# A change to a kernel

A Trainium2 kernel in raw Bass. Each change is traced through the code before it is run; then its result is given, and at the end why.

## The inputs

From the reference program:

~~~python
kernel_name = 'mk_conv_seq_d4_conv_nchw64_r4_9de1a8'
~~~

The reference program's inputs, by name, type and shape:

~~~text
x: float32 [8, 16, 64, 64]
L0_conv_ln_w: float32 [16]
L0_conv_ln_b: float32 [16]
L0_conv_w01: float32 [16, 1, 1, 7]
L0_conv_b01: float32 [16]
L0_conv_w11: float32 [16, 1, 1, 11]
L0_conv_b11: float32 [16]
L0_conv_w21: float32 [16, 1, 1, 21]
L0_conv_b21: float32 [16]
L0_conv_w02: float32 [16, 1, 7, 1]
L0_conv_b02: float32 [16]
L0_conv_w12: float32 [16, 1, 11, 1]
L0_conv_b12: float32 [16]
L0_conv_w22: float32 [16, 1, 21, 1]
L0_conv_b22: float32 [16]
L0_conv_proj_w: float32 [16, 16]
L0_conv_proj_b: float32 [16]
L1_conv_gauss_kernel: float32 [9, 9]
L1_conv_w1: float32 [16, 32]
L1_conv_b1: float32 [32]
L1_conv_w2: float32 [32, 1]
L1_conv_b2: float32 [1]
L2_conv_shift1: float32 [1, 16, 1, 1]
L2_conv_shift2: float32 [1, 16, 1, 1]
L2_conv_weight: float32 [16, 16, 3, 3]
L2_conv_w1: float32 [1, 16, 1, 1]
L2_conv_gamma: float32 [16]
L2_conv_beta: float32 [16]
L2_conv_running_mean: float32 [16]
L2_conv_running_var: float32 [16]
L3_conv_gauss_kernel: float32 [9, 9]
L3_conv_w1: float32 [16, 32]
L3_conv_b1: float32 [32]
L3_conv_w2: float32 [32, 1]
L3_conv_b2: float32 [1]
~~~

## The kernel

This version passes the check below. Parts that the changes do not touch are left out, as marked.

~~~python
from contextlib import ExitStack
import numpy as np
import concourse.bass as bass
from concourse import mybir
F32 = mybir.dt.float32
F32R = mybir.dt.float32r
ALU = mybir.AluOpType
ACT = mybir.ActivationFunctionType
P = 128
B, C, H, W = 8, 16, 64, 64
HEADS = 8
CP = C // HEADS
PIX = H * W
BANK = 512
ROWS = BANK // W
CHUNKS = PIX // BANK
PXT = PIX // P
KW = (21, 11, 7)
CENTRE = KW[0] // 2
BAND = H + W - 1
KG = 9
R = KG // 2
BLK = 8
PADDED = H + 2 * R
CB = W // BLK
RB = H // BLK
QC = 2 * BLK
HIDDEN = 32
HALF = B // 2
OFF_BAND = -1e34
TAPS = 9
LN_EPS = 1e-5
L2_EPS_SQ = 1e-24
NORM_EPS = 1e-5
VECS = ["ln_w", "ln_b", "proj_b", "shift1", "shift2", "gamma", "beta", "mean", "var", "w1",
        "g1_b1", "g1_b2", "g3_b1", "g3_b2"]
VEC = {name: i for i, name in enumerate(VECS)}
def spread(ap, shape):
    return ap.broadcast_to(list(shape))
def build(nc, d, band, out):
    keep = ExitStack()
    with keep:
        def sb(stack, name, shape):
            return stack.enter_context(nc.sbuf_tensor(name, shape, F32))
        def sem(name):
            return keep.enter_context(nc.semaphore(name))
        ident = sb(keep, "ident", [P, P])
        vec = sb(keep, "vec", [P, len(VECS)])
        pad_a = sb(keep, "pad_a", [P, PADDED, PADDED])
        ps = keep.enter_context(nc.psum_tensor("ps", [P, 8, BANK], F32))
        later = {}
        for name, shape in (("gmask", [P, 2, P]), ("outblk", [P, 2, 64]), ("hot", [P, 32]),
                            ("g1_gband", [P, 2, P]), ("g1_w1", [P, 2, P]), ("g1_w2", [P, 2, 32]),
                            ("g3_gband", [P, 2, P]), ("g3_w1", [P, 2, P]), ("g3_w2", [P, 2, 32]),
                            ("c_weight", [P, TAPS * P])):
            later[name] = (sb(keep, name, shape), sem(name + "_in"))
        with ExitStack() as l0:
            x0 = sb(l0, "x0", [P, PIX])
            xrow = sb(l0, "xrow", [P, HEADS, B, H])
            xcol = sb(l0, "xcol", [P, HEADS, B, W])
            toep = sb(l0, "toep", [P, 2, C, P])
            onehot = sb(l0, "onehot", [P, 8, 32])
            rn = sb(l0, "rn", [P, HEADS * 16])
            beta = sb(l0, "beta_o", [P, 2])
            projblk = sb(l0, "projblk", [P, P])
            const_in = sem("const_in")
            x_again = sem("x_again")
            with ExitStack() as ln:
                l0_norm(nc, sem, lambda n, s: sb(ln, n, s), d, ident, vec, pad_a, ps, x0,
                        xrow, xcol, toep, onehot, beta, projblk, const_in, later, band, x_again)
            o1c = sb(l0, "o1c", [P, HEADS, B, W])
            o2r = sb(l0, "o2r", [P, HEADS, B, H])
            with ExitStack() as cv:
                l0_conv(nc, sem, lambda n, s: sb(cv, n, s), ident, onehot, ps, xrow, xcol, toep, projblk,
                        beta, o1c, o2r, rn)
# ... lines 76 to 82 stand in the diff
                l0_attention(nc, sem, lambda n, s: sb(hd, n, s), ident, ps,
                             xrow, o1c, xcol, o2r, rn, attn_c, attn_r, after)
        pad_b = sb(keep, "pad_b", [P, PADDED, PADDED])
        norm = sb(keep, "norm", [P, 2])
        wb = keep.enter_context(nc.sbuf_tensor("wb", [P, TAPS, P], F32R))
        with ExitStack() as g:
            negative = sb(g, "negative", [P, TAPS * P])
            raw, raw_in = later["c_weight"]
            wb_ready = sem("wb_ready")
            blur(nc, sem, lambda n, s: sb(g, "g1_" + n, s), "g1", later, ident, vec, ps, pad_a, norm, pad_b, None, None,
                 beside=lambda dve: binary_weights(dve, raw, negative, wb, raw_in, wb_ready))
        with ExitStack() as c:
            binconv(nc, sem, lambda n, s: sb(c, n, s),
                    lambda n, s: c.enter_context(nc.sbuf_tensor(n, s, F32R)), vec, ps, wb, norm, pad_a, pad_b)
        with ExitStack() as g:
            blur(nc, sem, lambda n, s: sb(g, "g3_" + n, s), "g3", later, ident, vec, ps, pad_b, norm, None,
                 pad_a[:].rearrange("p h w -> p (h w)"), out)
def turned_view(lay):
    return lay[:].rearrange("p n b h -> p (n b h)").rearrange("p (m i) -> p m i", i=32)
def l0_norm(nc, sem, sb, d, ident, vec, pad_a, ps, x0, xrow, xcol, toep, onehot, beta,
            projblk, const_in, later, band, x_again):
    centre = sb("centre", [P, P])
    meansel = sb("meansel", [P, 32])
    var_row = sb("var_row", [P, 2 * BANK])
    taps = sb("taps", [2 * C, len(KW), BAND])
    windows = sb("windows", [P, 2, C, W])
    mask = sb("mask", [P, 2, 2])
    nb = len(KW) * C + 1
    bias_lhs = sb("bias_lhs", [nb, 2])
    bias_rhs = sb("bias_rhs", [nb, P])
    xc = sb("xc", [P, PIX])
    sq = sb("sq", [P, PIX])
    var = sb("var", [P, PXT * B])
    std = sb("std", [P, PXT * B])
    rstd = sb("rstd", [P, PXT, B])
    wide = sb("wide", [P, PXT, CP, B, HEADS])
    x_in = [sem(f"x_in{j}") for j in range(4)]
    centre_in = sem("centre_in")
    centred = sem("centred")
    xc_copied = sem("xc_copied")
    squared = sem("squared")
    bias_mm = sem("bias_mm")
    bias_read = sem("bias_read")
    zeroed = sem("zeroed")
    taps_in = sem("taps_in")
    taps_summed = sem("taps_summed")
    band_out = sem("band_out")
    windows_in = sem("windows_in")
    toep_ready = sem("toep_ready")
    var_mm = sem("var_mm")
    var_out = [sem(f"var_out{a}") for a in range(2)]
    var_turned = sem("var_turned")
    eps_added = sem("eps_added")
    rooted = sem("rooted")
    rstd_ready = sem("rstd_ready")
    rstd_wide = [sem(f"rstd_wide{cp}") for cp in range(CP)]
    rstd_spread = sem("rstd_spread")
    scaled = sem("scaled")
    normed = sem("normed")
    turned = sem("turned")
    evac_v = sem("evac_v")
    evac_s = sem("evac_s")
    CONSTS = 8
    with nc.Block() as block:
        @block.sync
        def _(sp):
            xv = d["x"].rearrange("b (n cp) h w -> cp b n (h w)", cp=CP)
            sp.dma_start(centre[:], d["centre"]).then_inc(centre_in, 16)
            for j in range(4):
                cols = slice(j * PIX // 4, (j + 1) * PIX // 4)
                for cp in range(CP):
                    sp.dma_start(x0[64 * cp:64 * cp + 64, cols],
                                 xv[cp].rearrange("b n f -> (b n) f")[:, cols]).then_inc(x_in[j], 16)
            sp.wait_ge(taps_summed, 2)
            sp.dma_start(band, taps[:, 0, :]).then_inc(band_out, 16)
            sp.wait_ge(band_out, 16)
            for t in range(2):
                for k in range(2):
                    src = bass.AP(tensor=band.tensor, offset=t * C * BAND, ap=[[1, W], [BAND, C], [1, W]])
                    part = slice(64 * k, 64 * k + 64) if t == 0 else slice(k, P, 2)
                    sp.dma_start(windows[part, t], src).then_inc(windows_in, 16)
            for name, (t, arrived) in later.items():
                sp.dma_start(t[:], d[name]).then_inc(arrived, 16)
            sp.wait_ge(centred, CHUNKS)
            sp.dma_start(x0[:], d["x"].rearrange("b c h w -> (b c) (h w)")).then_inc(x_again, 16)
        @block.gpsimd
        def _(pool):
# ... lines 170 to 172 left out
            pool.tensor_tensor(toep[:, 0].rearrange("p c (k w) -> p c k w", k=2),
                               spread(windows[:, 0, :, ::-1].unsqueeze(2), [P, C, 2, W]),
                               spread(mask[:, 0].unsqueeze(1).unsqueeze(3), [P, C, 2, W]), ALU.mult)\
# ... lines 176 to 181 left out
        def _(pe):
            pe.wait_ge(centre_in, 16)
            for j in range(CHUNKS):
                if j % 2 == 0:
                    pe.wait_ge(x_in[j // 2], 32)
                pe.matmul(ps[:, j, :], centre[:], x0[:, j * BANK:(j + 1) * BANK],
# ... lines 188 to 191 left out
            for a in range(2):
                pe.wait_ge(xc_copied, 6 + a)
                for q in range(4):
                    pe.wait_ge(squared, 4 * a + q + 1)
                    mm = pe.matmul(ps[32 * q:32 * q + 32, 5 + a, :], meansel[:],
                                   sq[:, BANK * (4 * a + q):BANK * (4 * a + q + 1)], start=True, stop=True)
                mm.then_inc(var_mm, 1)
            for a in range(2):
                pe.wait_ge(xc_copied, 1 + a)
                pe.wait_ge(var_out[a], 1)
                for c in range(4):
                    tr = pe.transpose(ps[:, a, P * c:P * c + P], var_row[:, BANK * a + P * c:BANK * a + P * c + P],
                                      ident[:])
                tr.then_inc(var_turned, 1)
            pe.wait_ge(bias_read, 1)
            for t in range(PXT):
                if t % 4 == 0:
                    for cp in range(CP):
                        pe.wait_ge(rstd_wide[cp], t // 4 + 1)
                tr = pe.transpose(ps[:, t // 4, P * (t % 4):P * (t % 4) + P],
                                  wide[:, t].rearrange("p c b n -> p (c b n)"), ident[:])
                if t % 4 == 3:
                    tr.then_inc(rstd_spread, 1)
            for base, lines in ((0, sq[:].rearrange("p (i m) -> p i m", m=P)),
                                (CHUNKS, sq[:].rearrange("p (m i) -> p i m", m=P))):
                for g in range(CHUNKS):
# ... lines 218 to 221 left out
                    for i in range(4):
                        tr = pe.transpose(ps[:, g, P * i:P * i + P], lines[:, 4 * g + i], ident[:])
                    tr.then_inc(turned, 1)
# ... lines 225 to 228 left out
        def widen(copy, j, cp):
            tiles = slice(4 * j, 4 * j + 4)
            copy(wide[:, tiles, cp], spread(rstd[:, tiles, :].unsqueeze(3), [P, 4, B, HEADS]))\
                .then_inc(rstd_wide[cp], 1)
        @block.scalar
        def _(act):
            act.dma_start(taps[:], d["taps"]).then_inc(taps_in, 16)
            for t, name in ((meansel, "meansel"), (ident, "ident"), (vec, "vec"), (bias_lhs, "bias_lhs"),
# ... lines 237 to 239 left out
            for j in range(CHUNKS):
# ... lines 241 to 248 left out
            for j in range(CHUNKS):
                widen(act.copy, j, 1)
            for j in range(CHUNKS):
                act.wait_ge(scaled, j + 1)
                act.activation(sq[:, j * BANK:(j + 1) * BANK], xc[:, j * BANK:(j + 1) * BANK],
                               ACT.Identity, bias=vec[:, VEC["ln_b"]:VEC["ln_b"] + 1],
                               scale=vec[:, VEC["ln_w"]:VEC["ln_w"] + 1]).then_inc(normed, 1)
            for lay, base in ((xrow, 0), (xcol, CHUNKS)):
                for g in range(1, CHUNKS, 2):
                    act.wait_ge(turned, base + g + 1)
                    act.copy(turned_out(lay, g), turned_in(g)).then_inc(evac_s, 1)
        @block.vector
        def _(dve):
            dve.wait_ge(taps_in, 16)
            for k in (1, 2):
                if k == 2:
                    dve.wait_ge(taps_summed, 1)
                dve.tensor_tensor(taps[:, 0], taps[:, 0], taps[:, k], ALU.add).then_inc(taps_summed, 1)
            for j in range(CHUNKS):
# ... lines 268 to 273 left out
            for a in range(2):
                dve.wait_ge(var_turned, a + 1)
                tiles = ps[:, a, :].rearrange("p (c q m) -> p q c m", c=4, q=4)[:, :, :, 0:B]
                dve.tensor_scalar(var[:].rearrange("p (a q c b) -> p a q c b", a=2, q=4, c=4)[:, a], tiles,
                                  LN_EPS, None, ALU.add).then_inc(eps_added, 1)
# ... lines 279 to 281 left out
            for j in range(CHUNKS):
                widen(dve.tensor_copy, j, 0)
            for j in range(CHUNKS):
# ... lines 285 to 287 left out
            for lay, base in ((xrow, 0), (xcol, CHUNKS)):
                for g in range(0, CHUNKS, 2):
                    dve.wait_ge(turned, base + g + 1)
                    dve.tensor_copy(turned_out(lay, g), turned_in(g)).then_inc(evac_v, 1)
def l0_conv(nc, sem, sb, ident, onehot, ps, xrow, xcol, toep, projblk, beta, o1c, o2r, rn):
    img = [sb(f"conv_img{t}", [P, H, W]) for t in range(2)]
    biased = sb("biased", [P, 4, BANK])
    sqs = sb("sqs", [P, HEADS, BANK])
    sums = sb("norm_sums", [P, BANK])
    nsq = sb("nsq", [P, HEADS, 4, HALF])
    root = sb("root", [P, HEADS * 16])
# ... lines 299 to 318 left out
    JOBS = 2 * CHUNKS
    TENSORS = ((xrow, 1, 0, 0), (o1c, 2, 0, 1), (xcol, 3, 1, 0), (o2r, 0, 1, 1))
    SUM_BANK, NORM_BANK = 6, 7
    STRIP = 16
    ON_POOL = (2, 5, 7)
    def lines(t, inner, strip, side):
        across, along = slice(STRIP * strip, STRIP * strip + STRIP), slice(32 * side, 32 * side + 32)
# ... lines 326 to 328 left out
    def wait_evacuated(eng, j, on_v, on_s):
        eng.wait_ge(on_v, j // 2 + 1)
        if j > 0:
            eng.wait_ge(on_s, (j + 1) // 2)
    with nc.Block() as block:
        @block.tensor
        def _(pe):
            for j in range(JOBS):
                t, n = divmod(j, HEADS)
                if j >= 4:
                    wait_evacuated(pe, j - 4, conv_v, conv_s)
                for cp in range(CP):
                    mm = pe.matmul(ps[:, j % 4, 256 * cp:256 * cp + 256], toep[:, t, CP * n + cp, :],
                                   channels(t, n)[:, cp], start=True, stop=True)
                mm.then_inc(conv_mm, 1)
            for j in range(JOBS):
                t, g = divmod(j, CHUNKS)
                if g == 0:
                    wait_evacuated(pe, (t + 1) * HEADS - 1, conv_v, conv_s)
# ... lines 348 to 351 left out
                for i in range(4):
                    mm = pe.transpose(ps[:, j % 4, P * i:P * i + P], turned_view(lay[t])[:, :, 4 * g + i], ident[:])
                mm.then_inc(turn_mm, 1)
            def norm_sums(i, half):
                heads = range(4 * half, 4 * half + 4)
                pe.wait_ge(squared_p, len(ON_POOL) * i + sum(m <= heads[-1] for m in ON_POOL))
                pe.wait_ge(squared_s, (HEADS - len(ON_POOL)) * i + sum(m not in ON_POOL for m in range(heads[-1] + 1)))
                for m in heads:
                    q = 32 * (m % 4)
                    mm = pe.matmul(ps[q:q + 32, SUM_BANK, :], onehot[:, 2 * TENSORS[i][1] + half, :], sqs[:, m, :],
                                   start=(i == 0 and half == 0), stop=(i == 3 and half == 1))
                mm.then_inc(summed, 1)
            for i, (_, _, t, inner) in enumerate(TENSORS):
                for g in range(CHUNKS):
                    j = CHUNKS * i + g
# ... lines 367 to 372 left out
                    strip, late = divmod(g, 2)
                    for cp in range(CP):
                        for side in range(2):
                            q = 64 * cp + 32 * side
                            mm = pe.matmul(ps[q:q + 32, j % 4, :],
                                           projblk[:, 64 * cp + 32 * late:64 * cp + 32 * late + 32],
                                           lines(t, inner, strip, side),
                                           start=True, stop=True)
                    mm.then_inc(proj_mm, 1)
# ... lines 382 to 386 left out
            for k in range(4):
                tr = pe.transpose(ps[:, NORM_BANK, P * k:P * k + P], sums[:, P * k:P * k + P], ident[:])
            tr.then_inc(nsq_mm, 1)
        @block.gpsimd
        def _(pool):
            for i in range(len(TENSORS)):
                pool.wait_ge(proj_out, CHUNKS * (i + 1))
# ... lines 394 to 398 left out
        def evacuate(eng, copy, odd, on_conv, on_turn):
            for j in range(odd, JOBS, 2):
                t, n = divmod(j, HEADS)
                eng.wait_ge(conv_mm, j + 1)
                copy(channels(t, n), ps[:, j % 4, :].rearrange("p (c b i) -> p c b i", c=CP, b=B))\
                    .then_inc(on_conv, 1)
            for j in range(odd, JOBS, 2):
                t, g = divmod(j, CHUNKS)
                eng.wait_ge(turn_mm, j + 1)
# ... lines 408 to 414 left out
        def _(act):
            def act_square(i, m):
                act.wait_ge(proj_out, CHUNKS * (i + 1))
# ... lines 418 to 422 left out
            for i, (_, _, t, _) in enumerate(TENSORS):
                for g in range(CHUNKS):
                    j = CHUNKS * i + g
# ... lines 426 to 428 left out
                    act.activation(biased[:, j % 4, :], ps[:, j % 4, :], ACT.Identity, bias=beta[:, t:t + 1],
                                   scale=1.0).then_inc(proj_biased, 1)
                    if i > 0 and g not in ON_POOL:
                        act_square(i - 1, g)
            for m in range(HEADS):
# ... lines 434 to 438 left out
        def _(dve):
            evacuate(dve, dve.tensor_copy, 0, conv_v, turn_v)
            for i, (dst, _, _, inner) in enumerate(TENSORS):
                for g in range(CHUNKS):
                    j = CHUNKS * i + g
                    strip, late = divmod(g, 2)
                    block = biased[:, j % 4, :].rearrange("p (a h q) -> p a h q", a=STRIP // 2, h=2) if inner == 0 else \
                        biased[:, j % 4, :].rearrange("p (a q h) -> p a h q", a=STRIP // 2, h=2)
                    dve.wait_ge(proj_biased, j + 1)
                    dve.transpose(dst[:, :, HALF * late:HALF * late + HALF, STRIP * strip:STRIP * strip + STRIP]
# ... lines 449 to 458 left out
def l0_attention(nc, sem, sb, ident, ps, o1r, o1c, o2c, o2r, rn, attn_c, attn_r, after):
    q1 = [sb(f"q1{s}", [P, B, H]) for s in range(2)]
    q2 = [sb(f"q2{s}", [P, B, W]) for s in range(2)]
    k1 = sb("k1", [P, B, H])
    k2 = sb("k2", [P, B, W])
# ... lines 464 to 466 left out
    V = H + 1
# ... lines 468 to 478 left out
    averaged = sem("averaged")
    attn_out = sem("attn_out")
    QUAD = [(64 * cp, 64 * cp + 64) for cp in range(CP)]
    NORM, SCORE, OUT = (0, 1), (2, 3), ((4, 5), (6, 7))
    def wait_apart(eng, semaphore, value):
        eng.wait_ge(semaphore, value)
        eng.nop(nofuse=True)
# ... lines 486 to 491 left out
    def spread_norms(pe, m, s, pair):
        if pair == 0:
            pe.wait_ge(rn_head, m + 1)
        for t in (2 * pair, 2 * pair + 1):
            if not (is0(m) and pair == 0):
                pe.wait_ge(unit, 4 * m + t - 1)
            for k in range(4):
                tr = pe.transpose(ps[:, NORM[t % 2], P * k:P * k + P],
                                  spread(rnh[s][:, 4 * t + k:4 * t + k + 1], [P, P]), ident[:])
            tr.then_inc(rn_spread, 1)
    def scores(pe, m, s):
        for t, (q, k) in enumerate(((q1[s], k1), (q2[s], k2))):
            pe.wait_ge(unit, 4 * m + 2 * t + 2)
            for b in range(B):
                for lo, hi in QUAD:
                    mm = pe.matmul(ps[lo:hi, SCORE[t], 64 * b:64 * b + 64], k[:, b, :], q[:, b, :],
                                   start=True, stop=True)
            mm.then_inc(score_mm, 1)
    def outputs(pe, m, s, t):
        wait_apart(pe, exped, 2 * m + t + 1)
        wait_apart(pe, v_head, 2 * m + t + 1)
        if not is0(m):
            wait_apart(pe, attn_out, 2 * m + t - 1)
        for first in range(2):
            for b0 in range(B // 2):
                for i, (b, bank) in enumerate(((b0, OUT[t][0]), (b0 + 4, OUT[t][1]))):
                    lo, hi = QUAD[first ^ i]
                    mm = pe.matmul(ps[lo:hi, bank, V * b0:V * b0 + V], e[t][lo:hi, b, :],
                                   v[s][t][lo:hi, b, :], start=True, stop=True)
        mm.then_inc(av_mm, 1)
    def pe_head(pe, m, s, more):
        scores(pe, m, s)
        for t in range(2):
            if more:
                spread_norms(pe, m + 1, 1 - s, t)
            outputs(pe, m, s, t)
    def values(act, m, s):
        for t, src in enumerate((o1c, o2r)):
            if not (isinstance(m, int) and m < 2):
                act.wait_ge(av_mm, 2 * (m - 2) + t + 1)
            act.copy(v[s][t][:, :, 0:H], head(src, m).rearrange("p (b h) -> p b h", b=B)).then_inc(v_head, 1)
    def act_head(act, m, s, more):
        for t in range(2):
            act.wait_ge(score_mm, 2 * m + t + 1)
            act.activation(flat(e[t]), ps[:, SCORE[t], :], ACT.Exp).then_inc(exped, 1)
        if more:
            values(act, m + 1, 1 - s)
    def normalise(dve, m, s, pair):
        dst = ((q1[s], k1), (q2[s], k2))[pair]
        src = ((o2r, o1r), (o1c, o2c))[pair]
        if not (isinstance(m, int) and m < 2):
            dve.wait_ge(attn_out, 2 * (m - 2) + 2)
        for i in range(2):
            t = 2 * pair + i
            dve.wait_ge(rn_spread, 4 * m + t + 1)
            dve.tensor_tensor(flat(dst[i]), head(src[i], m), ps[:, NORM[i], :], ALU.mult).then_inc(unit, 1)
    def finish(dve, m, s, t):
        sums = ps[:, OUT[t][0]:OUT[t][1] + 1, 0:HALF * V].rearrange("p k (b c) -> p k b c", c=V)
        dve.wait_ge(av_mm, 2 * m + t + 1)
        if not is0(m):
            dve.wait_ge(averaged, 2 * m + t - 1)
        dve.reciprocal(rz[t][:].rearrange("p (k b) -> p k b", k=2), sums[:, :, :, H]).then_inc(rz_ready, 1)
        dve.wait_ge(rz_ready, 2 * m + t + 1)
        if not is0(m):
            dve.wait_ge(attn_out, 2 * m + t - 1)
        dve.tensor_tensor(mean[t][:].rearrange("p (k b) h -> p k b h", k=2), sums[:, :, :, 0:H],
                          spread(rz[t][:].rearrange("p (k b) -> p k b", k=2).unsqueeze(3), [P, 2, HALF, H]),
                          ALU.mult).then_inc(averaged, 1)
        dve.wait_ge(averaged, 2 * m + t + 1)
        dst = (attn_c, attn_r)[t][:, :, bass.ds(m, 1), :].rearrange("p b o h -> p b (o h)")
        dve.tensor_tensor(dst, mean[t][:], (q2, q1)[t][s][:], ALU.add).then_inc(attn_out, 1)
    def dve_head(dve, m, s, more):
        for t in range(2):
            if more:
                normalise(dve, m + 1, 1 - s, t)
            finish(dve, m, s, t)
    def norms(pool, m, s):
        if not (isinstance(m, int) and m < 2):
            pool.wait_ge(rn_spread, 4 * (m - 1))
        pool.tensor_copy(rnh[s][:], rn[:, bass.ds(16 * m, 16)]).then_inc(rn_head, 1)
    def pool_head(pool, m, s, more):
        if more:
            norms(pool, m + 1, 1 - s)
    def heads_of(eng, head_steps):
        for m in range(2):
            head_steps(eng, m, m, True)
        with eng.Fori(0, 2) as i:
            for p in range(2):
                head_steps(eng, 2 * i + 2 + p, p, True)
        for m in range(HEADS - 2, HEADS):
            head_steps(eng, m, m % 2, m + 1 < HEADS)
# ... lines 583 to 588 stand in the diff
        def _(pe):
            for pair in range(2):
# ... lines 591 to 608 stand in the diff
            for s in range(2):
# ... lines 610 to 621 stand in the diff
    columns = attn_c[:].rearrange("p (q b) n w -> p q w (b n)", q=2)
    rows = attn_r[:].rearrange("p (q b) n h -> p q h (b n)", q=2)
    HALF_H, HALF_W, STRIP = H // 2, W // 2, 16
# ... lines 625 to 677 stand in the diff
        return sem_(f"{tag}_{name}")
    names = (tag + "_w1", tag + "_w2", tag + "_gband", "gmask", "hot")
    w1, w2, gband_in, gmask, hot = (later[name][0] for name in names)
    arrived = [later[name][1] for name in names]
    gband = sb("exponents", [P, 2, P])
    hid = [[sb(f"hid{s}{i}", [P, CB, BLK, BLK]) for i in range(2)] for s in range(2)]
    relu = sb("relu", [P, BANK])
    sm = [sb(f"sm{i}", [P, 4 * 4 * B]) for i in range(2)]
    scl = [sb(f"scl{i}", [P, 4, 4 * B]) for i in range(2)]
    diag = [[sb(f"diag{s}{h}", [P, 16, 32]) for h in range(2)] for s in range(2)]
    MX = C + 1
    xt = [sb(f"xt{g}", [P, CB, B, MX]) for g in range(RB + 1)]
    wgt = [[sb(f"wgt{s}{h}", [P, 2, 2, 2, 16, 32]) for h in range(2)] for s in range(2)]
    swung = [sb(f"swung{h}", [P, 16, 32]) for h in range(2)]
    rz = [sb(f"rzb{h}", [P, 16]) for h in range(2)]
    mix = sb("mix", [P, 16, 32])
    low = [sb(f"low{s}", [P, BANK]) for s in range(2)]
    stats = sb("stats", [P, RB, 6])
    mv = sb("mv", [P, 2])
    std = sb("stdb", [P, 2])
    shift = sb("shift", [P, 1])
    band_ready = sem("band_ready")
    ones_set = sem("ones_set")
    hid_mm = sem("hid_mm")
    hid_out = [sem(f"hid_out{i}") for i in range(2)]
    ks_mm = sem("ks_mm")
    relu_out = sem("relu_out")
    ks_turned = sem("ks_turned")
    small = sem("small")
    diag_ready = sem("diag_ready")
    staged = sem("staged")
    xt_mm = sem("xt_mm")
    xt_out_s = sem("xt_out_s")
    xt_out_v = sem("xt_out_v")
    logit = sem("logit")
    weight = sem("weight")
    blurred = sem("blurred")
    swung_out = sem("swung_out")
    rz_ready = sem("rz_ready")
    mixed = sem("mixed")
    low_ready = sem("low_ready")
    enhanced = sem("enhanced")
    stat = sem("stat")
    tail = sem("tail")
    rooted = sem("rooted")
    finished = [sem(f"finished{k}") for k in range(2)]
    stored = sem("stored")
    KS_BANK, XT_BANK, O_BANK = (4, 5), (6, 7), (6, 7)
    BATCH = 4
    XT_ON_ACT = 3
    def pixel_rows(r):
        return pad[:, BLK * r + R:BLK * r + R + BLK, R:R + W]
    def pair(n):
        return 2 * (n % 3)
    def pe_hidden(pe, r):
        if r >= 2:
            for i in range(2):
                pe.wait_ge(hid_out[i], r - 1)
        for i in range(2):
            part = slice(64 * i, 64 * i + 64)
            pe.matmul(ps[:, 2 * (r % 2) + i, :], w1[part, i, :],
                      pad[part, BLK * r + R:BLK * r + R + BLK, R:R + W], start=True, stop=True).then_inc(hid_mm, 1)
    def hid_in(r, i):
        return ps[:, 2 * (r % 2) + i, :].rearrange("p (r k c) -> p r k c", r=BLK, k=CB)
    def hid_to(r, i):
        return hid[r % 2][i][:].rearrange("p k r c -> p r k c")
    def act_hidden(act, r):
        act.wait_ge(hid_mm, 2 * r + 1)
        if r >= 2:
            act.wait_ge(ks_mm, r - 1)
        act.activation(hid_to(r, 0), hid_in(r, 0), ACT.Relu, bias=vec[:, VEC[tag + "_b1"]:VEC[tag + "_b1"] + 1],
                       scale=1.0).then_inc(hid_out[0], 1)
    def dve_hidden(dve, r):
        dve.wait_ge(hid_mm, 2 * r + 2)
        if r >= 2:
            dve.wait_ge(ks_mm, r - 1)
        dve.tensor_scalar(hid_to(r, 1), hid_in(r, 1), vec[:, VEC[tag + "_b1"]:VEC[tag + "_b1"] + 1], 0.0,
                          ALU.add, ALU.max).then_inc(hid_out[1], 1)
    def pe_ks(pe, r):
        for i in range(2):
            pe.wait_ge(hid_out[i], r + 1)
        for i in range(2):
            for k in range(4):
                px = hid[r % 2][i][:, 2 * k:2 * k + 2].rearrange("p t r c -> p (t r c)")
                mm = pe.matmul(ps[32 * k:32 * k + 32, KS_BANK[r // BATCH], P * (r % BATCH):P * (r % BATCH) + P],
                               w2[:, i, :], px, start=(i == 0), stop=(i == 1))
        mm.then_inc(ks_mm, 1)
    def dve_relu(dve, part):
        dve.wait_ge(ks_mm, BATCH * (part + 1))
        if part:
            dve.wait_ge(ks_turned, part)
        dve.tensor_scalar(relu[:], ps[:, KS_BANK[part], :], vec[:, VEC[tag + "_b2"]:VEC[tag + "_b2"] + 1],
                          0.0, ALU.add, ALU.max).then_inc(relu_out, 1)
    def pe_ks_turn(pe, part):
        pe.wait_ge(relu_out, part + 1)
        for k in range(BATCH):
            tr = pe.transpose(ps[:, KS_BANK[part], P * k:P * k + P], relu[:, P * k:P * k + P], ident[:])
        tr.then_inc(ks_turned, 1)
    def dve_small(dve, part):
        dve.wait_ge(ks_turned, part + 1)
        ks = ps[:, KS_BANK[part], :].rearrange("p (q m) -> p q m", m=32)[:, :, 0:B]
        dve.tensor_scalar(sm[0][:].rearrange("p (q b) -> p q b", b=B), ks, 20.0, 1.0, ALU.mult, ALU.add)\
            .then_inc(small, 1)
        dve.wait_ge(small, 3 * part + 1)
        dve.tensor_tensor(sm[1][:], sm[0][:], sm[0][:], ALU.mult).then_inc(small, 1)
        dve.wait_ge(small, 3 * part + 2)
        dve.reciprocal(scl[part][:].rearrange("p r q -> p (r q)"), sm[1][:]).then_inc(small, 1)
    def tile(g):
        spare = wgt[1][g // 4 % 2][:].rearrange("p t v u a n -> p (t v u a n)")
        return spare[:, 1024 * (g % 4):1024 * (g % 4) + 1024].rearrange("p (k r c) -> p k r c", k=CB, r=BLK)
    def pool_stage(pool, g):
        if g == 8:
            pool.wait_ge(xt_mm, 2)
        for odd in range(2):
            cols = pad[:, BLK * g:BLK * g + BLK, BLK * odd:BLK * odd + W]
            pool.tensor_copy(tile(g).rearrange("p (k o) r c -> p o k r c", o=2)[:, odd],
                             cols.rearrange("p r (k c) -> p k r c", c=QC)).then_inc(staged, 1)
    def xt_evacuated(eng, g, k):
        if k == 0 and g < XT_ON_ACT:
            eng.wait_ge(xt_out_s, g + 1)
        else:
            eng.wait_ge(xt_out_v, g + 1 if g < XT_ON_ACT else XT_ON_ACT + 2 * (g - XT_ON_ACT) + k + 1)
    def pe_xt(pe, g):
        pe.wait_ge(staged, 2 * g + 2)
        for k in range(2):
            if g > 0:
                xt_evacuated(pe, g - 1, k)
            for j in range(4):
                cb = 4 * k + j
                tr = pe.transpose(ps[:, XT_BANK[k], P * j:P * j + P],
                                  tile(g)[:, cb].rearrange("p r c -> p (r c)"), ident[:])
            tr.then_inc(xt_mm, 1)
    def xt_copy(eng, copy, g, k, done):
        eng.wait_ge(xt_mm, 2 * g + k + 1)
        copy(xt[g][:, 4 * k:4 * k + 4, :, 0:C],
             ps[:, XT_BANK[k], :].rearrange("p (k b m) -> p k b m", k=4, b=B)).then_inc(done, 1)
    def pe_fill(pe, f):
# ... lines 815 to 819 left out
        for g in range(4):
            part = slice(32 * g, 32 * g + 32)
            mm = pe.matmul(ps[:, pair(2 * f + g // 2) + g % 2, :], gband[part, t, :],
                           diag[r % 2][h][part].rearrange("p a n -> p (a n)"), start=True, stop=True)
        mm.then_inc(logit, 1)
    def act_weight(act, n):
# ... lines 826 to 829 left out
        act.activation(wgt[r % 2][h][:, t, parity].rearrange("p u a n -> p (u a n)"),
                       ps[:, pair(n):pair(n) + 2, :].rearrange("p u n -> p (u n)"), ACT.Exp).then_inc(weight, 1)
    def pe_blur(pe, r, h, parity):
# ... lines 833 to 838 left out
        for k in range(4):
            cb = 2 * k + parity
            for t in range(2):
                for j in range(4):
                    mm = pe.matmul(ps[32 * j:32 * j + MX, O_BANK[h], 64 * cb:64 * cb + 64],
                                   xt[r + t][:, cb, 2 * j + h, :], wgt[r % 2][h][:, t, parity, :, 4 * k + j, :],
                                   start=(t == 0), stop=(t == 1))
        if parity == 1:
            mm.then_inc(blurred, 1)
# ... lines 848 to 858 left out
    def dve_low(dve, r):
# ... lines 860 to 862 left out
        dve.transpose(low[r % 2][:], mix[:].rearrange("p a n -> p (a n)")).then_inc(low_ready, 1)
    def pool_enhance(pool, r):
        pool.wait_ge(low_ready, r + 1)
        rows = pixel_rows(r).rearrange("p r (k c) -> p r k c", c=BLK)
        pool.tensor_tensor(rows, rows, low[r % 2][:].rearrange("p (k r c) -> p r k c", k=CB, r=BLK), ALU.add)\
# ... lines 868 to 878 left out
    def quarter(j):
        return (pad[:, R + 16 * j:R + 16 * j + 16, R:R + W],
                result[:, j * PIX // 4:(j + 1) * PIX // 4].rearrange("p (h w) -> p h w", w=W))
    with nc.Block() as block:
        @block.sync
        def _(sp):
            if out is not None:
                for j in range(4):
                    sp.wait_ge(finished[j % 2], j // 2 + 1)
                    cols = slice(j * PIX // 4, (j + 1) * PIX // 4)
# ... lines 889 to 891 left out
        def _(pool):
# ... lines 893 to 912 left out
        def _(pe):
# ... lines 914 to 943 left out
        def _(act):
# ... lines 945 to 952 left out
            if out is not None:
                act.wait_ge(tail, 5)
                for j in range(1, 4, 2):
                    rows, dst = quarter(j)
                    act.activation(dst, rows, ACT.Identity, bias=shift[:, 0:1], scale=norm[:, 1:2])\
                        .then_inc(finished[1], 1)
        @block.vector
        def _(dve):
            for a in arrived[2:4]:
                dve.wait_ge(a, 16)
            for r in range(BATCH):
                dve_hidden(dve, r)
                if r == 0:
                    dve.scalar_tensor_tensor(out=gband[:].rearrange("p t m -> p (t m)"),
                                             in0=gband_in[:].rearrange("p t m -> p (t m)"), scalar=-4.5,
                                             in1=gmask[:].rearrange("p t m -> p (t m)"),
                                             op0=ALU.mult, op1=ALU.add).then_inc(band_ready, 1)
# ... lines 970 to 995 left out
            dve.tensor_scalar(std[:, 0:1], mv[:, 1:2], NORM_EPS, None, ALU.add).then_inc(tail, 1)
# ... lines 997 to 1013 left out
def binconv(nc, sem_, sb, sbr, vec, ps, wb, norm, pad, pad_to):
    def sem(name):
        return sem_("c_" + name)
# ... lines 1017 to 1023 left out
    shift_map = sb("shift_map", [P, ROWS + 2, W])
    bn = sb("bn", [P, 4])
    resid = [sb(f"resid{s}", [P, ROWS, W]) for s in range(2)]
    lin = [sb(f"lin{s}", [P, ROWS, W]) for s in range(2)]
# ... lines 1028 to 1038 left out
    col = lambda name: vec[:, VEC[name]:VEC[name] + 1]
    TAP_BANK = 7
    def piece_rows(g):
        return (0 if g == 0 else ROWS * g + 2), ROWS * g + ROWS + 2
    def piece(t, g, off=0):
        first, last = piece_rows(g)
        return t[:, off + first:off + last, off:off + HALO]
    def fresh(g):
        first, last = max(0, piece_rows(g)[0] - 1), min(H, piece_rows(g)[1] - 1)
        return pad[:, R + first:R + last, R:R + W]
    def chunk(t, g):
        return t[:, R + ROWS * g:R + ROWS * g + ROWS, R:R + W]
    with nc.Block() as block:
        @block.tensor
        def _(pe):
            for g in range(CHUNKS):
# ... lines 1055 to 1058 left out
                for t in range(TAPS):
                    dh, dw = t // 3, t % 3
                    for part in (high, rest):
                        mm = pe.matmul(ps[:, g % 4, :], wb[:, t, :],
                                       part[:, ROWS * g + dh:ROWS * g + dh + ROWS, dw:dw + W],
                                       start=(k == 0), stop=(k == 2 * TAPS - 1))
                        k += 1
                mm.then_inc(conv_mm, 1)
                if g == 0:
                    for t in range(TAPS):
                        mm = pe.matmul(ps[:, TAP_BANK, 2 * t:2 * t + 2], wb[:, t, :].bitcast(F32),
                                       vec[:, VEC["shift1"]:VEC["shift1"] + 2], start=True, stop=True)
                    mm.then_inc(tap_mm, 1)
        @block.scalar
        def _(act):
            for g in range(CHUNKS):
                act.wait_ge(normed, g + 1)
                act.copy(piece(high, g), piece(pad, g, R - 1)).then_inc(rounded, 1)
# ... lines 1077 to 1080 left out
        def _(dve):
# ... lines 1082 to 1084 left out
            def rest_of(g):
                dve.wait_ge(rounded, g + 1)
                dve.tensor_tensor(piece(rest, g), piece(pad, g, R - 1), piece(high, g).bitcast(F32),
                                  ALU.subtract).then_inc(split, 1)
            dve.tensor_scalar(bn[:, 2:3], col("var"), NORM_EPS, None, ALU.add).then_inc(bn_step, 1)
# ... lines 1090 to 1100 left out
            dve.scalar_tensor_tensor(out=bn[:, 1:2], in0=col("w1"), scalar=1.0, in1=bn[:, 0:1],
                                     op0=ALU.add, op1=ALU.mult).then_inc(bn_step, 1)
# ... lines 1103 to 1108 left out
            dve.scalar_tensor_tensor(out=tapk[:].rearrange("p r c -> p (r c)"), in0=taps[:, 1],
                                     scalar=col("w1"), in1=tap1[:], op0=ALU.mult, op1=ALU.add)\
                .then_inc(map_step, 1)
            step = 2
            for src, dst in ((lambda i: tapk[:, :, i], lambda i: colk[:, :, i]),
                             (lambda i: colk[:, i, :], lambda i: edge[:, i, :])):
                dve.wait_ge(map_step, step)
                dve.tensor_tensor(dst(0), src(1), src(2), ALU.add).then_inc(map_step, 1)
                dve.tensor_tensor(dst(2), src(0), src(1), ALU.add).then_inc(map_step, 1)
                dve.wait_ge(map_step, step + 2)
                dve.tensor_tensor(dst(1), dst(2), src(2), ALU.add).then_inc(map_step, 1)
# ... lines 1120 to 1123 left out
            dve.tensor_scalar(ef, ef, bn[:, 0:1], bn[:, 2:3], ALU.mult, ALU.add).then_inc(map_step, 1)
            dve.wait_ge(map_step, step + 1)
            first = step + 1
            for rows, cls in ((slice(0, 1), 0), (slice(1, ROWS + 1), 1), (slice(ROWS + 1, ROWS + 2), 2)):
                n = rows.stop - rows.start
                for cols, ccls in ((slice(0, 1), 0), (slice(1, W - 1), 1), (slice(W - 1, W), 2)):
# ... lines 1130 to 1132 left out
            for g in range(CHUNKS):
                if g + 3 < CHUNKS:
                    normalise(g + 3)
                if g + 2 < CHUNKS:
                    rest_of(g + 2)
                if g == 0:
                    dve.wait_ge(map_step, first + 9)
                if g >= 2:
                    dve.wait_ge(lin_ready, g - 1)
                at = 0 if g == 0 else 2 if g == CHUNKS - 1 else 1
                dve.tensor_tensor(resid[g % 2][:], chunk(pad, g), shift_map[:, at:at + ROWS], ALU.add)\
# ... lines 1144 to 1148 left out
                dve.scalar_tensor_tensor(out=lin[g % 2][:].rearrange("p r w -> p (r w)"), in0=ps[:, g % 4, :],
                                         scalar=bn[:, 1:2], in1=resid[g % 2][:].rearrange("p r w -> p (r w)"),
                                         op0=ALU.mult, op1=ALU.add).then_inc(lin_ready, 1)
# ... lines 1152 to 1156 left out
def shape_constants():
    ident = np.eye(P, dtype=np.float32)
    plane_b = (np.arange(P) // HEADS) % B
    same = plane_b[:, None] == plane_b[None, :]
    centre = (ident - same / C).astype(np.float32)
# ... lines 1162 to 1166 left out
    inside = (u >= 0) & (u < KG) & (v >= 0) & (v < KG)
    u, v, inside = (pixel_first(x) for x in (u, v, inside))
    gmask = np.where(inside, 0.0, OFF_BAND).astype(np.float32)
# ... lines 1170 to 1173 left out
    return {"ident": ident, "centre": centre, "meansel": meansel,
            "onehot": onehot, "mask": mask, "gmask": gmask, "hot": hot}, (u, v, inside)
def lay_out(i):
    a, (u, v, inside) = shape_constants()
    part = np.arange(P)
    plane_cp, plane_b, plane_n = part // 64, (part // HEADS) % B, part % HEADS
    chan = CP * plane_n + plane_cp
    own_b, own_c = np.divmod(part, C)
    f = {k: np.asarray(x) for k, x in i.items()}
    a["x"] = f["x"]
    vec = np.zeros((P, len(VECS)), np.float32)
    for name, src in (("ln_w", "L0_conv_ln_w"), ("ln_b", "L0_conv_ln_b"), ("proj_b", "L0_conv_proj_b"),
# ... lines 1186 to 1189 left out
        vec[:, VEC[name]] = f[src].reshape(C)[chan if name.startswith("ln") else own_c]
    for tag, lay in (("g1", "L1_conv_"), ("g3", "L3_conv_")):
        vec[:, VEC[tag + "_b1"]] = f[lay + "b1"][part % HIDDEN]
        vec[:, VEC[tag + "_b2"]] = f[lay + "b2"][0]
        w1 = np.zeros((P, 2, HALF, HIDDEN), np.float32)
        w1[part, own_b // HALF, own_b % HALF] = f[lay + "w1"][own_c]
        a[tag + "_w1"] = w1.reshape(P, 2, P)
        w2 = np.zeros((P, 2, 32), np.float32)
        for i in range(2):
            w2[part, i, HALF * i + part // HIDDEN] = f[lay + "w2"][part % HIDDEN, 0]
        a[tag + "_w2"] = w2
        g = np.zeros((P, 2, P), np.float32)
        g[inside] = f[lay + "gauss_kernel"][u[inside], v[inside]]
        a[tag + "_gband"] = g
    a["vec"] = vec
    taps = np.zeros((2, len(KW), C, BAND), np.float32)
    for t in range(2):
        for k, width in enumerate(KW):
            first = W - 1 - width // 2
            taps[t, k, :, first:first + width] = f[f"L0_conv_w{2 - k}{t + 1}"].reshape(C, width)
    a["taps"] = taps.transpose(0, 2, 1, 3).reshape(2 * C, len(KW), BAND)
    one = np.ones(1, np.float32)
# ... lines 1212 to 1215 left out
    same = plane_b[:, None] == plane_b[None, :]
# ... lines 1217 to 1220 left out
    outblk = np.zeros((CP, 2, 32, 2, HALF, C), np.float32)
    for cp in range(CP):
        for k in range(2):
            for q in range(32):
                outblk[cp, k, q, k, q // HEADS] = pw[:, CP * (q % HEADS) + cp]
    a["outblk"] = outblk.reshape(P, 2, 64)
# ... lines 1227 to 1232 left out
def kernel(**inputs):
# ... lines 1234 to 1238 left out
    out = nc.dram_tensor("out", (B, C, H, W), F32, kind="ExternalOutput").ap()
# ... lines 1240 to 1243 left out
~~~

## The check

Each version is built for the chip and then run in the instruction-level simulator with its race detector on. The run must end, and the outputs must be finite and agree with the reference within bounds. A version can fail by a data race, a semaphore race, a deadlock, NaN or inf, wrong values, a read of memory that it has not written, or a refusal by the build. The simulator fills memory that was never written with NaN and refuses most reads of bytes that still belong to an earlier tile.

## Change 1, to the kernel above

~~~diff
--- before.py
+++ after.py
@@ -76,7 +76,7 @@
             attn_c = sb(l0, "attn_c", [P, B, HEADS, W])
             attn_r = sb(l0, "attn_r", [P, B, HEADS, H])
             with ExitStack() as hd:
-                after = l0_out(sem, lambda n, s: sb(hd, n, s), vec, ps, x0, x_again, attn_c, attn_r,
+                after = l0_out(sem, lambda n, s: sb(hd, n, s), vec, ps, ident, x0, x_again, attn_c, attn_r,
                                later["outblk"], pad_a,
                                [t[:].rearrange("p n b h -> p (n b h)").rearrange("p (q a l) -> p q a l", q=2, l=32)
                                 for t in (xrow, xcol)])
@@ -583,6 +583,8 @@
     def wait_attention(eng, t):
         eng.wait_ge(unit, 4 * HEADS)
         eng.wait_ge(attn_out, 2 * HEADS - 1 + t)
+    def wait_sums(eng, t):
+        eng.wait_ge(averaged, 2 * HEADS - 1 + t)
     out_tensor, out_scalar, out_vector = after
     with nc.Block() as block:
         @block.tensor
@@ -591,18 +593,18 @@
                 spread_norms(pe, 0, 0, pair)
             pe.wait_ge(ones_set, 2 * 2)
             heads_of(pe, pe_head)
-            out_tensor(pe, wait_attention)
+            out_tensor(pe, wait_attention, wait_sums)
         @block.scalar
         def _(act):
             values(act, 0, 0)
             heads_of(act, act_head)
-            out_scalar(act, wait_attention)
+            out_scalar(act, wait_attention, wait_sums)
         @block.vector
         def _(dve):
             for pair in range(2):
                 normalise(dve, 0, 0, pair)
             heads_of(dve, dve_head)
-            out_vector(dve, wait_attention)
+            out_vector(dve, wait_attention, wait_sums)
         @block.gpsimd
         def _(pool):
             norms(pool, 0, 0)
@@ -610,12 +612,14 @@
                 for t in range(2):
                     pool.memset(v[s][t][:, :, H:V], 1.0).then_inc(ones_set, 1)
             heads_of(pool, pool_head)
-def l0_out(sem, sb, vec, ps, x0, x_again, attn_c, attn_r, out_weights, pad, turned):
+def l0_out(sem, sb, vec, ps, ident, x0, x_again, attn_c, attn_r, out_weights, pad, turned):
     bias2 = sb("bias2", [P, 1])
     cols_turned = sem("o_cols_turned")
     rows_turned = sem("o_rows_turned")
     projected = sem("o_projected")
-    added = sem("o_added")
+    four_tiles = sem("o_four_tiles")
+    biased_s = sem("o_biased_s")
+    biased_v = sem("o_biased_v")
     bias2_ready = sem("o_bias2")
     outblk, outblk_in = out_weights
     turned_c, turned_r = turned
@@ -625,53 +629,81 @@
     def corner(g):
         strip, right = divmod(g, 2)
         return STRIP * strip, HALF_W * right, strip // 2, right
-    def on_tensor(pe, wait_attention):
-        def project(g):
-            top, left, low, right = corner(g)
+    def patch(image, g):
+        top, left, _, _ = corner(g)
+        return image[:].rearrange("p (h w) -> p h w", w=W)[:, top:top + STRIP, left:left + HALF_W]
+    def inside(g):
+        top, left, _, _ = corner(g)
+        return pad[:, R + top:R + top + STRIP, R + left:R + left + HALF_W]
+    def on_tensor(pe, wait_attention, wait_sums):
+        def tile(cp, k, g, moving, stop):
+            part = slice(64 * cp + 32 * k, 64 * cp + 32 * k + 32)
+            for q in range(2):
+                mm = pe.matmul(ps[64 * q:64 * q + 64, g, :], outblk[part, k, :], moving(part, q),
+                               start=False, stop=stop)
+            return mm
+        def column_tile(cp, g):
+            top, left, low, _ = corner(g)
             first = top - HALF_H * low
-            for q in range(2):
-                pe.matmul(ps[64 * q:64 * q + 64, g, :], outblk[:, low, :],
-                          turned_c[:, q, left:left + HALF_W, first:first + STRIP].rearrange("p w h -> p h w"),
-                          start=True, stop=False)
-            for q in range(2):
-                mm = pe.matmul(ps[64 * q:64 * q + 64, g, :], outblk[:, right, :],
-                               turned_r[:, q, top:top + STRIP, :], start=False, stop=True)
-            mm.then_inc(projected, 1)
+            return tile(cp, low, g, lambda part, q: turned_c[part, q, left:left + HALF_W, first:first + STRIP]
+                 .rearrange("p w h -> p h w"), False)
+        def row_tile(cp, g):
+            top, _, _, right = corner(g)
+            return tile(cp, right, g, lambda part, q: turned_r[part, q, top:top + STRIP, :], cp != cp_first(g))
+        def cp_first(g):
+            return g // 2 % 2
+        pe.wait_ge(x_again, 16)
+        for g in range(CHUNKS):
+            if g == 4:
+                wait_sums(pe, 0)
+            if g == 6:
+                wait_sums(pe, 1)
+            pe.matmul(ps[:, g, :], ident[:], patch(x0, g), start=True, stop=False)
         pe.wait_ge(outblk_in, 16)
-        pe.wait_ge(cols_turned, 2 * 4)
-        for g in range(CHUNKS):
-            if g % 2 == 0:
-                pe.wait_ge(rows_turned, 2 * (g // 2) + 2)
-            project(g)
-    def on_scalar(act, wait_attention):
+        for right in range(2):
+            pe.wait_ge(cols_turned, 4 * right + 4)
+            for turn in range(2):
+                if right or turn:
+                    pe.wait_ge(four_tiles, 2 * right + turn)
+                for strip in range(4):
+                    g = 2 * strip + right
+                    mm = column_tile(cp_first(g) ^ turn, g)
+                mm.then_inc(four_tiles, 1)
+        for pair in range(2):
+            pe.wait_ge(rows_turned, 4 * pair + 4)
+            for turn in range(2):
+                if turn or pair == 0:
+                    pe.wait_ge(four_tiles, 4 + pair + turn)
+                for g in range(4 * pair, 4 * pair + 4):
+                    mm = row_tile(cp_first(g) ^ turn, g)
+                    if turn == 1:
+                        mm.then_inc(projected, 1)
+                    elif g == 4 * pair + 3:
+                        mm.then_inc(four_tiles, 1)
+    def on_scalar(act, wait_attention, wait_sums):
         wait_attention(act, 0)
-    def on_vector(dve, wait_attention):
+        act.wait_ge(bias2_ready, 1)
+        for g in (0, 1, 2, 3, 4, 6):
+            act.wait_ge(projected, g + 1)
+            act.activation(inside(g), ps[:, g, :].rearrange("p (h w) -> p h w", w=HALF_W), ACT.Identity,
+                           bias=bias2[:, 0:1], scale=1.0).then_inc(biased_s, 1)
+    def on_vector(dve, wait_attention, wait_sums):
         pb = vec[:, VEC["proj_b"]:VEC["proj_b"] + 1]
         dve.tensor_tensor(bias2[:], pb, pb, ALU.add).then_inc(bias2_ready, 1)
-        dve.wait_ge(bias2_ready, 1)
         wait_attention(dve, 1)
         for j in range(4):
             for q in range(2):
                 part = slice(STRIP * j, STRIP * j + STRIP)
                 dve.transpose(turned_c[:, q, part], columns[:, q, part]).then_inc(cols_turned, 1)
-        def add(g):
-            top, left, low, right = corner(g)
-            dve.wait_ge(projected, g + 1)
-            dve.scalar_tensor_tensor(
-                out=pad[:, R + top:R + top + STRIP, R + left:R + left + HALF_W],
-                in0=ps[:, g, :].rearrange("p (h w) -> p h w", w=HALF_W), scalar=bias2[:, 0:1],
-                in1=x0[:].rearrange("p (h w) -> p h w", w=W)[:, top:top + STRIP, left:left + HALF_W],
-                op0=ALU.add, op1=ALU.add).then_inc(added, 1)
-        dve.wait_ge(x_again, 16)
         for j in range(4):
             for q in range(2):
                 part = slice(STRIP * j, STRIP * j + STRIP)
                 dve.transpose(turned_r[:, q, part], rows[:, q, part]).then_inc(rows_turned, 1)
-            if j > 0:
-                add(2 * j - 2)
-                add(2 * j - 1)
-        add(CHUNKS - 2)
-        add(CHUNKS - 1)
+        dve.wait_ge(bias2_ready, 1)
+        for g in (5, 7):
+            dve.wait_ge(projected, g + 1)
+            dve.tensor_scalar(inside(g), ps[:, g, :].rearrange("p (h w) -> p h w", w=HALF_W), bias2[:, 0:1], None,
+                              ALU.add).then_inc(biased_v, 1)
     return on_tensor, on_scalar, on_vector
 def blur(nc, sem_, sb, tag, later, ident, vec, ps, pad, norm, to_clear, result, out, beside=None):
     def sem(name):
~~~

### Trace

1. The hunks.
- Call site: `ident` is passed to `l0_out`.
- `wait_sums(eng, t)` is new and waits `averaged >= 15 + t`. It is passed to all three tails.
- Semaphores: `added` goes; `four_tiles`, `biased_s` and `biased_v` come.
- `patch` slices `x0`; `inside` slices `pad`.
- PE: eight seed matmuls `ident x patch(x0, g)` into `ps[:, g, :]`, `start=True`. Then 32-row tiles `outblk[part, k, :]` with `start=False` into `ps[64q:64q+64, g, :]`, columns first, then rows, chained by `four_tiles`.
- ACT evacuates banks 0, 1, 2, 3, 4, 6 into `pad` with `bias2`.
- DVE: the `bias2_ready` wait moves down, the `x_again` wait goes, the `add` calls go, and banks 5 and 7 are evacuated by `tensor_scalar`.

2. Removed waits on PE. Before, the first write of any bank stood behind `pe.wait_ge(cols_turned, 2 * 4)`. Those increments follow `wait_attention(dve, 1)`, which is `unit >= 32` and `attn_out >= 16`. Now the first writes are the seeds, behind `x_again`, and `wait_sums` only from g = 4. Each bank needs its own test against the last attention reader.

3. Seeds g = 0, 1 (the NORM banks). Are the DVE reads in `normalise` done? The last ones are for head 7 and raise `unit` to 32. `scores(pe, 7)` waits `unit >= 4*7 + 2t + 2`, which is 30 for t = 0 and 32 for t = 1. PE has passed 32 before the seeds, so both banks are free.

4. Seeds g = 2, 3 (the SCORE banks). ACT's Exp reads them and raises `exped`. `outputs(pe, 7, s, t)` waits `exped >= 15` and then `>= 16`. The last of 16 Exp reads is complete before the seeds are issued.

5. Seeds g = 4 to 7 (the OUT banks). `finish` reads `sums` in the reciprocal and in the multiply that raises `averaged`. For m = 7, t = 0 the value reaches 15 and for t = 1 it reaches 16. `wait_sums(pe, 0)` is 15, before g = 4, and `wait_sums(pe, 1)` is 16, before g = 6. The reciprocal is ordered ahead of the multiply by `rz_ready`. The multiply waited `av_mm`, so the earlier row-tiled PE writes to these banks are complete too. The `attn_out` add reads only `mean` and `q`, in SBUF.

6. Seed operands. `x0` was last written by the reload, and `pe.wait_ge(x_again, 16)` covers it. `patch` is [128, 16, 32] = 512 fp32 columns, one bank. `ident` was loaded and used by PE in `l0_norm`. The layout `(b c)` on partitions equals that of the old `in1`, so the seed supplies the same residual. The Trainium skill, "PSUM — Partial Sum Buffer", says a non-zero seed should go through an identity matmul with `first_mm`. It clears the bank on four quadrants and sets the bits on all 512 columns, so each later `start=False` matmul adds.

7. Arithmetic of the split. `outblk[cp, k, q, k, q // HEADS]` is non-zero for selector k only on partitions `64cp + 32k` to `+32`. The two tiles cp = 0, 1 with `k = low` or `right` hold all non-zero rows of the old 128-row matmul. `cp_first(g) ^ turn` takes both values over the two turns. `stop` is `cp != cp_first(g)`, true on turn 1 of the rows, the last write of the bank. Stationary and moving operands share `part`, starting at 0, 32, 64 or 96.

8. Column phase, `cols_turned`. The DVE increments come in the order j = 0..3, q = 0, 1, each strip 16 values of w. `right = 0` reads `0:32`, strips 0 and 1, 4 increments. `right = 1` reads `32:64` and needs 8. The waits are 4 and 8. The bytes of `turned_c` are `xrow`, last read by `normalise`, closed by `unit >= 32` in `wait_attention` as before.

9. Row tiles in the column phase. The Trainium skill, "TensorE: Matmul & The Clock Gate", states that matmuls on different row groups run concurrently, though they start and end in program order. So here writes of different 32-row tiles into the same partitions of one bank need a wait or an explicit drain between them. For right = 0, turn 0: g = 0, 2, 4, 6 have cp 0, 1, 0, 1 and low 0, 0, 1, 1, so rows 0, 64, 32, 96, each on its own bank. Turn 1 swaps cp on the same banks behind `four_tiles >= 1`. Right = 1 waits 2, then 3. After the phase the count is 4. The increment sits on the last matmul of a group.

10. Seed against first column tile. Bank 0 gets a 128-row seed and later a 32-row tile. PE waits `cols_turned >= 4` between them, but DVE's transposes depend on `attn_out`, not on the seeds. No semaphore marks the seeds' completion, for any bank. The seed uses all four row groups, so it shares rows with every tile, and it ends first in program order. Whether the detector counts a full-array matmul against a 32-row tile as two row tiles, the Trainium skill does not say. This stays open.

11. Row phase. Pair 0, turn 0 waits `rows_turned >= 4` (strips 0, 1, tops 0 and 16) and `four_tiles >= 4`. g = 0..3 use rows 0, 32, 64, 96 on banks 0..3, and g = 3 raises 5. Turn 1 waits `4 + 0 + 1 = 5`, and `projected` goes 1..4. Pair 1, turn 0 waits `rows_turned >= 8` only. Banks 4..7 were last written in the column phase, completed at the wait for 4. g = 7 raises 6. Turn 1 waits `4 + 1 + 1 = 6`. All six waits have their increment earlier on PE, so none hangs.

12. Semaphore meaning. `projected`, `four_tiles`, `cols_turned` and `rows_turned` each have a single incrementing engine. `projected >= g + 1` marks the q = 1 matmul of bank g, after its q = 0 partner.

13. Evacuation. ACT reads banks 0 to 4 and 6, DVE reads 5 and 7, so no bank has two readers, and PE does not write bank g after `projected` passes g + 1. The eight `inside(g)` patches are disjoint and cover 64 x 64. `bias2` is written by DVE, and both readers wait `bias2_ready >= 1`. ACT takes a PSUM input, an SBUF output and a pointer bias, the form used in `l0_conv`; DVE has one PSUM input. The sum is x0 + projections + 2 `proj_b`, as before. `biased_s` and `biased_v` are never waited on, like `added`; the block ends there.

14. Weighing. The bank handovers close on `unit`, `exped` and `averaged`, the values match, and the counts match. The riskiest new access is the seed into banks 6 and 7, closed by `wait_sums(pe, 1)`. The one open point is step 10, a possible bank conflict between seed and first 32-row tile, held only by PE program order and the shared rows. The forecast is a pass, with a race report as the main alternative.

Verdict before the run: it passes the check (chance of passing: 66 in 100).

### Result

The version passed the check. It also gave the right result on a Trainium2 chip.

## Why change 1 passed

A near version failed with a data race:

~~~text
PsumBankConflict: PSUM bank conflict (core 0): PE WRITE(ps) and the earlier PE WRITE(ps) both use PSUM bank 0, partitions 0-31, and nothing orders them: the earlier instruction is PE instruction #1030 and engine PE is only synchronized with PE instructions through #1021. PSUM collision: two Tensor Engine matmuls from different row tiles (stationary operands at SBUF partitions 0 and 64, tiling mode 32x64) write the same PSUM bank quadrant (partitions 0-63 and 0-63) without ordering. The PE array runs different row tiles of one tiling mode concurrently; on trn2 this is NRT error 1004 (PSUM_COLLISION) at 4 or more fp32 columns per matmul and silently wrong sums at 1-2 columns.
[cut]
~~~

From that version to this one:

~~~diff
--- before.py
+++ after.py
@@ -618,4 +618,5 @@
     rows_turned = sem("o_rows_turned")
     projected = sem("o_projected")
+    four_tiles = sem("o_four_tiles")
     biased_s = sem("o_biased_s")
     biased_v = sem("o_biased_v")
@@ -645,5 +646,5 @@
             top, left, low, _ = corner(g)
             first = top - HALF_H * low
-            tile(cp, low, g, lambda part, q: turned_c[part, q, left:left + HALF_W, first:first + STRIP]
+            return tile(cp, low, g, lambda part, q: turned_c[part, q, left:left + HALF_W, first:first + STRIP]
                  .rearrange("p w h -> p h w"), False)
         def row_tile(cp, g):
@@ -663,14 +664,21 @@
             pe.wait_ge(cols_turned, 4 * right + 4)
             for turn in range(2):
-                for strip in (0, 1, 2, 3):
+                if right or turn:
+                    pe.wait_ge(four_tiles, 2 * right + turn)
+                for strip in range(4):
                     g = 2 * strip + right
-                    column_tile(cp_first(g) ^ turn, g)
+                    mm = column_tile(cp_first(g) ^ turn, g)
+                mm.then_inc(four_tiles, 1)
         for pair in range(2):
             pe.wait_ge(rows_turned, 4 * pair + 4)
             for turn in range(2):
+                if turn or pair == 0:
+                    pe.wait_ge(four_tiles, 4 + pair + turn)
                 for g in range(4 * pair, 4 * pair + 4):
                     mm = row_tile(cp_first(g) ^ turn, g)
                     if turn == 1:
                         mm.then_inc(projected, 1)
+                    elif g == 4 * pair + 3:
+                        mm.then_inc(four_tiles, 1)
     def on_scalar(act, wait_attention, wait_sums):
         wait_attention(act, 0)
~~~

The weakest place is the split of each 128-row projection into 32-row tiles that add into one bank. In the column phase `column_tile(cp_first(g) ^ turn, g)` writes bank 0 twice. With g = 0 and `low` = 0, turn 0 uses `outblk` partitions 0 to 31 and turn 1 uses 64 to 95, both into `ps[0:64, 0, :]` for q = 0.

The message names this pattern: bank 0, stationary operands at partitions 0 and 64, mode 32x64, output partitions 0-63. This column pair is likely the one reported, being the first such pair in the new code.

The rule comes from the message and from the Trainium skill, "PSUM — Partial Sum Buffer": different row tiles of one tiling mode run concurrently, so two of them may not write one bank quadrant without a semaphore wait or an explicit drain between them. Program order on PE is not enough, and on trn2 at 512 columns this is error 1004.

The near version had no such semaphore. This version puts `mm.then_inc(four_tiles, 1)` on the last matmul of each group of four banks (the turn 1 groups of the row phase raise `projected` instead) and `pe.wait_ge(four_tiles, 2 * right + turn)` ahead of the next group. Turn 1 on bank 0 waits for 1. The row phase waits 4, 5 and 6 through `4 + pair + turn`. Matmuls end in program order, so one increment covers its group.

The trace in hindsight. Step 9 decided it, with step 11 for the row phase: both tied each change of row tile on a bank to a `four_tiles` wait, and the values 1, 2, 3, 4, 5, 6 recount correctly. One claim of step 10 is false: that no semaphore marks the seeds' completion "for any bank". The first 32-row tiles on banks 1, 3, 5 and 7 stand behind `four_tiles >= 2`, which a matmul issued after all eight seeds raises, and matmuls end in program order. The claim holds only for banks 0, 2, 4 and 6.

The doubt of step 10, the 128-row seed against the first 32-row tile, is settled for the check: no conflict was reported, and the message limits the rule to row tiles "of one tiling mode". The chip run also gave the right result.

Steps 3 and 4 take `heads_of` to call `pe_head` for head 7, which is printed. Steps 6 and 13 lean partly on left-out lines: the wait for the load of `ident`, and what follows the block for readers of `pad`.

To carry over. When a 128-row matmul is split into 32-row tiles that accumulate into one PSUM bank, list the stationary start partition of every write per bank. Check that each change of row tile within one tiling mode, on one bank quadrant, has a PE wait that covers the earlier group's last matmul, or an explicit drain.
